# A change to a kernel

A Trainium2 kernel in raw Bass. Each change is traced through the code before it is run; then its result is given, and at the end why.

## The inputs

From the reference program:

~~~python
kernel_name = 'mk_hybrid_d1_jaxref_r8_07c625'
~~~

The reference program's inputs, by name, type and shape:

~~~text
L0_attn_a_x: float32 [16, 256, 128]
L0_attn_a_wq: float32 [128, 128]
L0_attn_a_wk: float32 [128, 128]
L0_attn_a_wv: float32 [128, 128]
L0_attn_b_w_q: float32 [16, 64, 128]
L0_attn_b_w_k: float32 [16, 64, 128]
L0_attn_b_w_v: float32 [16, 64, 128]
L0_attn_b_w_o: float32 [1024, 128]
L0_ffn_W1: float32 [8, 128, 512]
L0_ffn_b1: float32 [8, 512]
L0_ffn_W2: float32 [8, 512, 128]
L0_ffn_b2: float32 [8, 128]
L0_ffn_Wr: float32 [128, 8]
L0_ffn_br: float32 [8]
~~~

## The kernel

This version passes the check below. Parts that the changes do not touch are left out, as marked.

~~~python
from contextlib import ExitStack
import numpy as np
import concourse.bass as bass
from concourse import mybir
F32 = mybir.dt.float32
F32R = mybir.dt.float32r
BF16 = mybir.dt.bfloat16
I32 = mybir.dt.int32
ALU = mybir.AluOpType
ACT = mybir.ActivationFunctionType
AX = mybir.AxisListType
P = 128
NB, M, D = 16, 256, 128
TPB = M // P
NT = NB * TPB
H, DK = 16, 64
NPAIR = H // 2
E, F = 8, 512
FC = F // P
GROUPS = 2
GB = NB // GROUPS
GT = GB * TPB
NJ = GT + E - 1
NL = GROUPS * NJ
DI = D + 1
NONE = GT * P
W1W = F + FC
# ... lines 28 to 34 stand in the diff
XCHUNKS = ((0, 4), (4, NJ))
C_ID, C_UP, C_ONE = 0, P, 2 * P
C_ZERO, C_MASK = 3 * P, 4 * P
# ... lines 38 to 43 left out
def ds(i, n=1):
    return bass.ds(i, n)
def fixed(v):
    return isinstance(v, int)
def wait(eng, sem, value):
    if not fixed(value) or value > 0:
        eng.wait_ge(sem, value)
def peeled(body, first, last, n=2):
    for s in range(first, last):
        body(s, s % n)
# ... lines 54 to 59 stand in the diff
    peeled(step, 2 * RING, second, RING)
    peeled(step, second, second + RING, RING)
    peeled(step, second + RING, tail, RING)
    for s in range(tail, NL + 5):
        step(s, s % RING)
        if beside is not None and NL <= s < NL + 4:
# ... lines 66 to 72 stand in the diff
            return ctx.enter_context(nc.sbuf_tensor(name, shape, dt))
        def sem(name):
            return ctx.enter_context(nc.semaphore(name))
        xs_dram = [nc.dram_tensor(f"xs_dram{k}", [P * NJ, DI], F32, kind="Internal").ap() for k in range(4)]
        yt_dram = [nc.dram_tensor(f"yt_dram{k}", [NONE + P * NJ, D], F32, kind="Internal").ap() for k in range(4)]
        X = sb("X", [P, NT, D])
        idle = sb("idle", [P, 512], BF16)
        CST = sb("CST", [P, C_W])
        ident = CST[:, C_ID:C_ID + P]
# ... lines 82 to 90 stand in the diff
        W1S = sb("W1S", [P, E, W1W])
        W2S = sb("W2S", [P, E, W2W])
        WRS = sb("WRS", [P, E])
        BRS = sb("BRS", [P, E])
        LN = {}
        for n in "AFB":
# ... lines 97 to 103 stand in the diff
        TOK = sb("TOK", [P, NT, DI])
        XY = sb("XY", [P, NL, DI])
        lent = XY[:, NJ:NL, :].rearrange("p j d -> p (j d)")
        xs1 = sb("xs1", [P, 2, D])
        w1b1 = sb("w1b1", [P, 2, W1W])
        xnT = sb("xnT", [P, 2, M])
# ... lines 110 to 118 stand in the diff
        nbb, rsb, rib = (sb(n, [P, 4, TPB]) for n in ("nbb", "rsb", "rib"))
        pb = sb("pb", [P, 4, 3 * P])
        pT = sb("pT", [P, 4, 3 * P])
        vb = sb("vb", [P, 2, TPB, H * DK])
        yT = sb("yT", [P, 2, NPAIR, M])
# ... lines 124 to 127 left out
        hT = yflat[:, RING * W2W:RING * W2W + 2 * F].rearrange("p (a c t) -> p a c t", a=2, c=FC)
        fT = sb("fT", [P, 2, M])
        LG = sb("LG", [P, NT, E])
# ... lines 131 to 155 left out
        xsT = pb[:, 3, 0:2 * P].rearrange("p (a t) -> p a t", a=2)
        PS = ctx.enter_context(nc.psum_tensor("PS", [P, 8, 512], F32))
        s_cst, s_x0, s_x1, s_wa, s_wb, s_wr, s_w1, s_w2, s_xs0 = (
# ... lines 159 to 169 stand in the diff
        gathered = [sem(f"gathered{k}") for k in range(4)]
        last_gathered = [sem(f"last_gathered{q}") for q in range(4)]
        s_ids = sem("numbers_in")
        xs_in = [[sem(f"xs_in{k}_{c}") for c in range(len(XCHUNKS))] for k in range(4)]
        returned, lent_returned = [sem(f"returned{k}") for k in range(4)], sem("lent_returned")
        f_in, f_xT_ps, f_xT, f_w, f_h_ps, f_gelu, f_y_ps, f_y = (
            sem("f_" + n) for n in ("in", "xT_ps", "xT", "w", "h_ps", "gelu", "y_ps", "y"))
        b_wh, b_wl = (sem(n) for n in ("b_wh", "b_wl"))
        b_comb, b_xT_ps, b_xT, b_xl, b_v_ps, b_v, b_out_ps, b_x = (
            sem("b_" + n) for n in ("comb", "xT_ps", "xT", "xl", "v_ps", "v", "out_ps", "x"))
        b_qk_ps, b_qk, b_s_ps, b_nb, b_exp, b_rinv, b_p, b_pT_ps, b_pT, b_av, b_y = (
            sem("b_h" + n) for n in ("qk_ps", "qk", "s_ps", "nb", "exp", "rinv", "p", "pT_ps", "pT", "av", "y"))
        dve_waited, pool_waited = sem("dve_waited"), sem("pool_waited")
        x_done, s_out = sem("x_done"), sem("out_stored")
        block = ctx.enter_context(nc.Block())
        @block.sync
        def _(sp):
            xv = x.rearrange("b (t p) d -> p (b t) d", p=P)
# ... lines 188 to 196 stand in the diff
            sp.wait_ge(s_zero, 3)
            for k in range(4):
                sp.dma_start(xs_dram[k].rearrange("(p j) d -> p j d", p=P), XY[:, 0:NJ, :]).then_inc(s_xs0, 16)
            sp.dma_start(W1S[:, :, 0:F], W1.rearrange("e d f -> d e f")).then_inc(s_w1, 16)
            sp.dma_start(W1S[:, :, F:W1W], b1t).then_inc(s_w1, 16)
            for c in range(FC):
                sp.dma_start(W2S[:, :, c * D:(c + 1) * D],
                             W2[:, c * P:(c + 1) * P, :].rearrange("e p d -> p e d")).then_inc(s_w2, 16)
            sp.dma_start(W2S[:, :, FC * D:W2W], b2.rearrange("(a e) d -> a e d", a=1).to_broadcast([P, E, D])
                         ).then_inc(s_w2, 16)
            sp.dma_start(WQKB[:, 0, :], w_q).then_inc(s_wb, 16)
            sp.dma_start(WQKB[:, 1, :], w_k).then_inc(s_wb, 16)
            sp.dma_start(WVB, wv_b).then_inc(s_wb, 16)
            sp.dma_start(WO[:, :, :], w_o.rearrange("(a p) d -> p a d", p=P)).then_inc(s_wb, 16)
            for k in range(4):
                g = k % GROUPS
                xsv = xs_dram[k].rearrange("(p j) d -> p j d", p=P)
                sp.wait_ge(scattered[k], 16 * GT)
                for c, (j0, j1) in enumerate(XCHUNKS):
                    sp.dma_start(XY[:, g * NJ + j0:g * NJ + j1, :], xsv[:, j0:j1, :]).then_inc(xs_in[k][c], 16)
                if k % 2 == 1:
                    for kk in (k - 1, k):
                        sp.wait_ge(returned[kk], 16 * (NJ - LENT if kk == 1 else NJ))
                        if kk == 1:
                            sp.wait_ge(lent_returned, 16 * LENT)
                        ytv = yt_dram[kk][0:NONE, :].rearrange("(t p) d -> p t d", p=P)
                        t0 = GT * (kk % GROUPS)
                        for q in range(4) if kk == 3 else (0,):
                            a, b = (4 * q, 4 * q + 4) if kk == 3 else (0, GT)
                            sp.dma_start(TOK[:, t0 + a:t0 + b, 0:D], ytv[:, a:b, :]).then_inc(
                                last_gathered[q] if kk == 3 else gathered[kk], 16)
            ov = out.rearrange("b (t p) d -> p (b t) d", p=P)
            for q in range(8):
                sp.wait_ge(x_done, q + 1)
                sp.dma_start(ov[:, 4 * q:4 * q + 4, :], X[:, 4 * q:4 * q + 4, :]).then_inc(s_out, 16)
            sp.wait_ge(s_out, 8 * 16)
        @block.gpsimd
        def _(pool):
            nc.gpsimd.memset(XY[:, 0:NJ, 0:D], 0.0).then_inc(s_zero, 1)
            pool.wait_ge(s_ids, 16)
            nc.gpsimd.tensor_copy(XY[:, 0:NJ, D].bitcast(I32), IDS[:, NT:NT + NJ]).then_inc(s_zero, 1)
            nc.gpsimd.tensor_copy(TOK[:, :, D].bitcast(I32), IDS[:, 0:NT]).then_inc(s_zero, 1)
            pool.wait_ge(s_castb, 1)
            def rstd(ln, n, slot):
                pool.wait_ge(ln["s_var"], n + 1)
                nc.gpsimd.tensor_tensor(ln["rstd"][:, slot, :], ln["var"][:, slot, :], half[:, :],
                                        ALU.pow).then_inc(ln["s_rstd"], 1)
            def scatter(k, t):
                tile = GT * (k % GROUPS) + t
                nc.gpsimd.indirect_dma_start(
                    out=xs_dram[k], out_offset=bass.IndirectOffsetOnAxis(ap=POS[:, tile:tile + 1], axis=0),
# ... lines 248 to 254 stand in the diff
                    if k == 1 and j == LENT:
                        attn_b(0, 0)
                    tile = NJ * (k % GROUPS) + j
                    pool.wait_ge(f_y, NJ * k + j + 1)
                    nc.gpsimd.indirect_dma_start(
                        out=yt_dram[k],
                        out_offset=bass.IndirectOffsetOnAxis(ap=XY[:, tile, D:DI].bitcast(I32), axis=0),
                        in_=XY[:, tile, 0:D], in_offset=None).then_inc(
                            lent_returned if k == 1 and j < LENT else returned[k], 16)
            def attn_a(s, u):
                if has(s - 4):
                    rstd(LN["F"], s - 4, u)
                if has(s):
                    rstd(LN["A"], s, u)
                b = s - 1
                if has(b):
# ... lines 271 to 278 stand in the diff
            for s in range(ROUTE0_AT, NB + 5):
                attn_a(s, s % 2)
                if s == ROUTE0_AT + 2:
# ... lines 282 to 289 left out
            def attn_b(s, u, more=None):
                hb, fb, gb, v = s - 1, s - 2, s - 3, (u + 1) % 2
                for q in range(QUADS):
                    b, t = (hb, q - 1) if q >= 1 else (fb, QUADS - 1)
                    for i in range(4):
                        if has(b):
                            pool.wait_ge(b_rinv, b * H + (4 * t + i + 1))
                            pool.sem_inc(pool_waited)
                            nc.gpsimd.tensor_scalar(pb[:, i, 0:P], pb[:, i, 0:P], rib[:, i, 0:1], 1.0,
                                                    ALU.mult, ALU.mult)
                            nc.gpsimd.tensor_scalar(pb[:, i, P:3 * P], pb[:, i, P:3 * P],
# ... lines 301 to 309 stand in the diff
                        rstd(LN["F"], fb + NB, u)
            def scatter2(h):
                if h == 0:
# ... lines 313 to 329 left out
        def _(act):
            def router_copy(n, slot, bank):
                act.wait_ge(r_xT_ps, n + 1)
                wait(act, r_lg_ps, n - 1)
                nc.scalar.copy(fT[:, slot, :], PS[:, bank, 0:M]).then_inc(r_xT, 1)
            def attn_a(s, u, beside=None):
                v = (u + 1) % 2
# ... lines 337 to 343 stand in the diff
                    router_copy(b, v, 7)
                b = s - 3
                if has(b):
# ... lines 347 to 386 stand in the diff
            def experts(layer):
                n0 = NL * layer
                def ring(j):
                    return n0 if fixed(j) and j < 2 else n0 + (j - 1)
                def step(s, u):
                    w, v = u % 2, (u + 1) % 2
                    j = s - 2
                    if has(j, NL):
                        act.wait_ge(f_xT_ps, n0 + (j + 1))
                        wait(act, f_h_ps, ring(j))
                        nc.scalar.copy(xsT[:, w, :], PS[:, 2 + w, 0:P]).then_inc(f_xT, 1)
                    j = s - 3
                    if has(j, NL):
                        act.wait_ge(f_h_ps, n0 + (j + 1))
                        wait(act, f_y_ps, ring(j))
                        for c in range(FC):
                            last = nc.scalar.activation(hT[:, v, c, :], PS[:, v, c * P:(c + 1) * P], ACT.Gelu,
                                                        bias=w1b1[:, v, F + c:F + c + 1])
# ... lines 405 to 409 left out
            def weight_parts(q):
# ... lines 411 to 413 left out
                nc.scalar.copy(one_pass(WQKh[:, q // 2, c]), WQKB[:, q // 2, c]).then_inc(b_wh, 1)
            def attn_b(s, u, q0=0, q1=QUADS):
                hb, fb, gb, v = s - 1, s - 2, s - 3, (u + 1) % 2
                def exp(b, hh):
# ... lines 418 to 421 left out
                    r, bank = hh % 4, S_BANKS[hh % 4]
                    nc.scalar.activation(pb[:, r, 0:P], PS[:, bank, 0:P], ACT.Exp, bias=nbb[:, r, 0:1],
                                         scale=-1.0, accum_out=rsb[:, r, 0:1])
                    nc.scalar.activation(pb[:, r, P:3 * P], PS[:, bank, P:3 * P], ACT.Exp,
                                         bias=nbb[:, r, 1:2], scale=-1.0,
                                         accum_out=rsb[:, r, 1:2]).then_inc(b_exp, 1)
                def qk_copy(n, i):
                    act.wait_ge(b_qk_ps, n + 1)
                    wait(act, b_s_ps, n - 1)
                    nc.scalar.copy(qk[:, i, :, :].rearrange("p a m -> p (a m)"), PS[:, QK_BANK, :]).then_inc(b_qk, 1)
                def y_copy(b, pair, bank):
# ... lines 433 to 435 left out
                    nc.scalar.copy(yT[:, v if b is hb else u, pair, :], PS[:, bank, 0:M]).then_inc(b_y, 1)
                for q in range(q0, q1):
# ... lines 438 to 448 left out
                    if q == 1 and has(gb):
                        router_copy(gb + NB, v, ONCE_BANK)
                    if q == 3 and has(s):
                        act.wait_ge(b_xT_ps, s + 1)
                        nc.scalar.copy(one_pass(xh[:, u, :]), PS[:, ONCE_BANK, 0:M]).then_inc(b_xT, 1)
                    if has(hb):
                        act.wait_ge(b_v_ps, hb * QUADS + (q + 1))
                        nc.scalar.copy(vb[:, v, :, q * M:(q + 1) * M],
                                       PS[:, V_BANK, :].rearrange("p (t c) -> p t c", t=TPB)).then_inc(b_v, 1)
                    if has(b):
                        exp(b, 4 * t + 3)
# ... lines 460 to 466 left out
            for s in range(ROUTE0_AT - 1, NB + 5):
                attn_a(s, s % 2, (lambda: route(0)) if s == ROUTE0_AT else None)
                if s >= NB + 1:
                    weight_parts(s - (NB + 1))
            nc.scalar.copy(one_pass(WVBh[:, :]), WVB).then_inc(b_wh, 1)
# ... lines 472 to 477 left out
            attn_b(ROUTE2_AT, 1, 1, QUADS)
            peeled(attn_b, 12, 16)
            peeled(attn_b, 16, 19)
# ... lines 481 to 486 stand in the diff
            nc.vector.tensor_copy(onesb[:, :], CST[:, C_ONE:C_ONE + P])
            nc.vector.memset(half[:, :], -0.5).then_inc(s_castb, 1)
            def bn_stats(ln, n, tile, slot):
                dve.sem_inc(dve_waited)
                for i in range(TPB):
                    last = nc.vector.bn_stats(ln["stats"][:, slot, i, :], X[:, ds(tile + i), :])
                last.then_inc(ln["s_stats"], 1)
            def bn_aggr(ln, n, slot):
                dve.wait_ge(ln["s_stats"], n + 1)
                dve.sem_inc(dve_waited)
                for i in range(TPB):
                    last = nc.vector.bn_aggr(ln["mv"][:, slot, i, :], ln["stats"][:, slot, i, :])
                last.then_inc(ln["s_mv"], 1)
            def norm_var(ln, n, slot):
                dve.wait_ge(ln["s_mv"], n + 1)
                nc.vector.tensor_scalar(ln["var"][:, slot, :], ln["mv"][:, slot, :, 1], EPS, None,
                                        ALU.add).then_inc(ln["s_var"], 1)
            def norm_stats(ln, n, tile, slot):
                bn_stats(ln, n, tile, slot)
                bn_aggr(ln, n, slot)
                norm_var(ln, n, slot)
# ... lines 508 to 514 stand in the diff
            def logits(n, tile, bank):
                dve.wait_ge(r_lg_ps, n + 1)
                nc.vector.tensor_tensor(LG[:, ds(tile, TPB), :],
                                        PS[:, bank, M:M + TPB * E].rearrange("p (t e) -> p t e", t=TPB),
                                        BRS[:, None, :].to_broadcast([P, TPB, E]), ALU.add).then_inc(r_lg, 1)
            def attn_a(s, u, parts=()):
                v = (u + 1) % 2
                def part():
                    for _ in parts:
                        return
                if fixed(s) and s == 0:
# ... lines 526 to 548 stand in the diff
                if has(f):
                    bn_aggr(LN["F"], f, u)
                part()
                if has(s):
                    bn_aggr(LN["A"], s, u)
                part()
                if has(f):
                    wait(dve, LN["F"]["s_out"], f - 1)
                    norm_var(LN["F"], f, u)
                part()
                if has(s):
                    norm_var(LN["A"], s, u)
                part()
                if fixed(s) and s == 1:
# ... lines 563 to 573 stand in the diff
                    nc.vector.scalar_tensor_tensor(out=nbF[:, u, :], in0=LN["F"]["mv"][:, u, :, 0], scalar=-1.0,
                                                   in1=LN["F"]["rstd"][:, u, :], op0=ALU.mult,
                                                   op1=ALU.mult).then_inc(s_nbF, 1)
                part()
                b = s - 2
# ... lines 579 to 596 stand in the diff
                        dve.wait_ge(a_xT_ps, s - 1)
                    norm_apply(LN["A"], s, TPB * s, u)
                part()
                b = s - 1
# ... lines 601 to 609 stand in the diff
                t0 = g * GT
                lg = LG[:, t0:t0 + GT, :]
                done = [STEPS * k]
# ... lines 613 to 617 left out
                def over_e(ap):
                    return ap.unsqueeze(2).to_broadcast([P, GT, E])
                dve.wait_ge(r_lg, GB * (k + 1))
                yield from then(nc.vector.reduce_max(r_mx[:, :], lg, AX.X))
                yield from then(nc.vector.tensor_tensor(r_sh[:, :, :], lg, over_e(r_mx[:, :]), ALU.subtract))
                yield from then(nc.vector.tensor_tensor(r_eq[:, :, :], lg, over_e(r_mx[:, :]), ALU.is_equal))
                e8 = CST[:, C_E8:C_E8 + E]
                yield from then(nc.vector.tensor_tensor(r_eq[:, :, :], r_eq[:, :, :], e8[:, None, :].to_broadcast([P, GT, E]),
                                             ALU.mult))
                yield from then(nc.vector.reduce_max(r_best[:, :], r_eq[:, :, :], AX.X))
                yield from then(nc.vector.tensor_tensor(r_hot[:, :, :].rearrange("p e t -> p t e"),
                                             e8[:, None, :].to_broadcast([P, GT, E]), over_e(r_best[:, :]),
                                             ALU.is_equal))
                dve.wait_ge(r_exp, k + 1)
                yield from then(nc.vector.reduce_sum(r_den[:, :], r_ex[:, :, :], AX.X))
                yield from then(nc.vector.reciprocal(GATE[:, t0:t0 + GT], r_den[:, :]))
# ... lines 634 to 638 left out
                yield from then(nc.vector.tensor_tensor_scan(r_inc[:, :, :].rearrange("p e t -> p (e t)"),
                                                  CST[:, C_SCAN:C_SCAN + E * GT], tot, 0.0, ALU.mult, ALU.add))
# ... lines 641 to 667 left out
            def experts(layer):
# ... lines 669 to 671 left out
                def step(s, u):
# ... lines 673 to 676 left out
                    if has(j, NL):
                        n = n0 + j
                        dve.wait_ge(f_y_ps, n + 1)
                        nc.vector.tensor_tensor(XY[:, ds(j), 0:D], PS[:, 6 + v, 0:D],
                                                w2b2[:, (u - 5) % RING, FC * D:W2W], ALU.add).then_inc(f_y, 1)
                    j = s - 2
                    if has(j, NL):
# ... lines 684 to 691 left out
                        nc.vector.tensor_copy(w2b2[:, (u - 2) % RING, :], W2S[:, ds(e), :]).then_inc(f_w, 1)
                    j = s
                    if has(j, NL):
# ... lines 695 to 699 left out
                        nc.vector.tensor_copy(xs1[:, w, :], XY[:, ds(j), 0:D]).then_inc(f_in, 1)
# ... lines 701 to 720 left out
            def attn_b(s, u, q0=0, q1=QUADS, parts=(), so_many=(0, 0, 0, 0)):
                hb, fb, gb, v = s - 1, s - 2, s - 3, (u + 1) % 2
# ... lines 723 to 731 left out
                def reciprocal(b, hh):
                    cnt = b * H + hh
                    dve.wait_ge(b_exp, cnt + 1)
                    wait(dve, b_p, cnt - 3)
                    nc.vector.reciprocal(rib[:, hh % 4, :], rsb[:, hh % 4, :]).then_inc(b_rinv, 1)
                def pT_copy(b, hh, bank):
                    dve.wait_ge(b_pT_ps, b * H + (hh + 1))
                    wait(dve, b_av, b * NPAIR + (hh // 2 - 1))
                    nc.vector.tensor_copy(pT[:, hh % 4, :], PS[:, bank, 0:3 * P]).then_inc(b_pT, 1)
# ... lines 741 to 745 left out
                for q in range(q0, q1):
# ... lines 747 to 771 left out
                    if q == 2 and has(fb):
# ... lines 773 to 775 left out
                        nc.vector.tensor_tensor(X[:, ds(TPB * fb, TPB), :],
                                                PS[:, OUT_BANK, 0:TPB * D].rearrange("p (t d) -> p t d", t=TPB),
                                                X[:, ds(TPB * fb, TPB), :], ALU.add).then_inc(b_x, 1)
                    if has(b):
                        reciprocal(b, 4 * t + 2)
# ... lines 781 to 787 left out
                    if q == 2 and has(gb):
                        logits(gb + NB, TPB * gb, ONCE_BANK)
                    if q == 3 and has(s):
                        dve.wait_ge(b_xT, s + 1)
                        nc.vector.tensor_tensor(one_pass(xl[:, u, :]), PS[:, ONCE_BANK, 0:M], xh[:, u, :],
                                                ALU.subtract).then_inc(b_xl, 1)
                    if q == 0 and has(s):
                        if fixed(s) and s in (0, GB):
# ... lines 796 to 802 stand in the diff
                        bn_stats(LN["B"], s, TPB * s, u)
                        bn_aggr(LN["B"], s, u)
                        norm_var(LN["B"], s, u)
                    if q == 2 and has(s):
                        wait(dve, b_xT_ps, s - 1)
                        norm_apply(LN["B"], s, TPB * s, u)
                    if q == 3 and has(fb):
                        dve.wait_ge(b_x, fb + 1)
                        bn_stats(LN["F"], fb + NB, TPB * fb, u)
                        bn_aggr(LN["F"], fb + NB, u)
                        norm_var(LN["F"], fb + NB, u)
                    part(left)
                    if has(b):
                        reciprocal(b, 4 * t + 3)
# ... lines 817 to 821 left out
            for s in range(ROUTE0_AT - 1, NB + 5):
# ... lines 823 to 826 left out
                if s >= NB + 1:
                    weight_parts(s - (NB + 1))
# ... lines 829 to 848 left out
        def _(pe):
            mm, tr = nc.tensor.matmul, nc.tensor.transpose
            def split(ps, lhs, rhs):
                mm(ps, one_pass(lhs[0]), one_pass(rhs[0]), start=True, stop=False)
                mm(ps, one_pass(lhs[0]), one_pass(rhs[1]), start=False, stop=False)
                return mm(ps, one_pass(lhs[1]), one_pass(rhs[0]), start=False, stop=True)
# ... lines 855 to 864 stand in the diff
                for i in range(TPB):
                    last = mm(PS[:, bank, M + i * E:M + (i + 1) * E], fT[:, slot, i * P:(i + 1) * P], WRS[:, :],
                              start=True, stop=True)
                last.then_inc(r_lg_ps, 1)
            def attn_a(s, u, beside=None):
                v = (u + 1) % 2
                b = s - 1
                if has(b):
                    pe.wait_ge(LN["A"]["s_out"], b + 1)
                    wait(pe, a_xT, b)
                    for i in range(TPB):
                        last = tr(PS[:, 4, i * P:(i + 1) * P], LN["A"]["out"][:, v, i, :], ident)
                    last.then_inc(a_xT_ps, 1)
                b = s - 5
                if has(b):
# ... lines 880 to 886 stand in the diff
                    wait(pe, a_pT, b)
                    for kc in range(TPB):
                        for i in range(TPB):
# ... lines 890 to 913 stand in the diff
                if has(b):
                    router(b, v, 7)
                if beside is not None:
                    beside()
                b = s - 3
                if has(b):
                    pe.wait_ge(a_pT, b + 1)
                    pe.wait_ge(a_v, b + 1)
# ... lines 922 to 937 stand in the diff
                hot = r_hot[:, :, :].rearrange("p e t -> p (e t)")
                mm(PS[:, bank, c0:c0 + E * GT], upperb[:, :], hot, start=True, stop=True)
                mm(PS[:, bank, c0 + E * GT:c0 + 2 * E * GT], onesb[:, :], hot, start=True,
                   stop=True).then_inc(r_pre_ps, 1)
            def experts(layer):
# ... lines 943 to 945 left out
                def step(s, u):
                    v, w, r = (u + 1) % 2, u % 2, u % RING
                    j = s - 1
                    if has(j, NL):
# ... lines 950 to 952 left out
                        tr(PS[:, 2 + v, 0:P], xs1[:, v, :], ident).then_inc(f_xT_ps, 1)
                    j = s - 3
                    if has(j, NL):
# ... lines 956 to 959 left out
                        for c in range(FC):
                            last = mm(PS[:, v, c * P:(c + 1) * P], w1b1[:, v, c * P:(c + 1) * P], xsT[:, v, :],
# ... lines 962 to 981 left out
            def attn_b(s, u, q0=0, q1=QUADS):
                hb, fb, gb, v = s - 1, s - 2, s - 3, (u + 1) % 2
# ... lines 984 to 1001 left out
                def scores(n, half):
# ... lines 1003 to 1010 left out
                for q in range(q0, q1):
# ... lines 1012 to 1015 left out
                    if has(bb):
                        wait(pe, b_y, bb * NPAIR + pair)
                        transposes(bb, 2 * pair, T_BANK)
                        pe.wait_ge(b_v, hb * QUADS + q if has(hb) else NB * QUADS)
# ... lines 1020 to 1026 left out
                    ob, k0, slot = (hb, 0, v) if q == 3 else (fb, 2 * q + 2, u)
                    if has(ob):
# ... lines 1029 to 1033 left out
                        for k in (k0, k0 + 1):
                            for i in range(TPB):
                                last = mm(PS[:, OUT_BANK, i * D:(i + 1) * D], yT[:, slot, k, i * P:(i + 1) * P],
# ... lines 1037 to 1044 left out
                    if has(hb):
                        wait(pe, b_v, hb * QUADS + q)
                        for i in range(TPB):
                            last = split(PS[:, V_BANK, i * M:(i + 1) * M], [a[:, i * P:(i + 1) * P] for a in x_],
                                         [w_[:, q * M:(q + 1) * M] for w_ in (WVBh, WVBl)])
# ... lines 1050 to 1052 left out
                    if has(b):
                        transposes(b, 4 * t, S_BANKS[0])
                    if q in (1, 2, 3) and has(b):
# ... lines 1056 to 1062 stand in the diff
                            keep_clock((11, 10)[s - (NB + 1)], T_BANK)
                    if q == 3 and has(s):
                        pe.wait_ge(LN["B"]["s_out"], s + 1)
                        for i in range(TPB):
                            last = tr(PS[:, ONCE_BANK, i * P:(i + 1) * P], LN["B"]["out"][:, u, i, :], ident)
# ... lines 1068 to 1079 left out
                    if has(hb):
                        if q == 1 and has(gb):
                            pe.wait_ge(r_xT, gb + (NB + 1))
                        if q == 2 and has(gb):
                            pe.wait_ge(r_lg, gb + (NB + 1))
                        if q == 3 and has(s):
                            pe.wait_ge(b_xl, s + 1)
                        scores(n, 0)
                        scores(n, 1)
# ... lines 1089 to 1094 left out
            for s in range(ROUTE0_AT - 1, NB + 5):
                attn_a(s, s % 2, (lambda: route(0)) if s == ROUTE0_AT else None)
                if s >= NB + 2:
                    keep_clock((7, 10, 10)[s - (NB + 2)], 4)
# ... lines 1099 to 1112 left out
ROUTE_PLACES = ((4, M), (5, 0), (6, M), (5, 0))
STEP_BEHIND = ((22, 26, 28), (4, 8, 12, 16, 20, 24, 28))
SCATTER_PACE = (tuple(2 + t for t in range(GT)), tuple(7 + 3 * t // 4 for t in range(GT)))
_OUT = (NB, M, D)
def tables():
# ... lines 1118 to 1127 stand in the diff
    cst[:, C_UP:C_UP + P] = r[:, None] < r[None, :]
    cst[:, C_ONE:C_ONE + P] = 1.0
    cst[:, C_ZERO:C_ZERO + P] = 0.0
    cst[:, C_MASK:C_MASK + P] = np.where(r[:, None] < r[None, :], MASKED, 0.0)
# ... lines 1132 to 1152 stand in the diff
        "wv_b": a["attn_b_w_v"].reshape(H * DK, D).T,
        "w_o": a["attn_b_w_o"],
        "W1": a["ffn_W1"],
        "b1t": a["ffn_b1"].reshape(E, FC, P).transpose(2, 0, 1),
        "W2": a["ffn_W2"],
        "b2": a["ffn_b2"],
        "Wr": a["ffn_Wr"],
        "br": a["ffn_br"],
        "cst": cst,
    }
    arrays = {f"in_{n}": np.ascontiguousarray(v) for n, v in arrays.items()}
# ... lines 1164 to 1167 left out
    build(nc, *args, out)
    r = _run(nc, [arrays], core_ids=[0])
    return r.results[0]["out_dram"]
~~~

## The check

Each version is built for the chip and then run in the instruction-level simulator with its race detector on. The run must end, and the outputs must be finite and agree with the reference within bounds. A version can fail by a data race, a semaphore race, a deadlock, NaN or inf, wrong values, a read of memory that it has not written, or a refusal by the build. The simulator fills memory that was never written with NaN and refuses most reads of bytes that still belong to an earlier tile.

## Change 1, to the kernel above

~~~diff
--- before.py
+++ after.py
@@ -28,7 +28,6 @@
 W2W = FC * D + D
 RING = 4
 EPS = 1e-5
-SCALE_A = float(1.0 / np.sqrt(np.float32(D)))
 SCALE_B = float(1.0 / np.sqrt(np.float32(DK)))
 MASKED, HIGHEST = -3.0e38, 3.4e38
 LENT = 20
@@ -54,6 +53,8 @@
 QUADS = NPAIR // 2
 S_BANKS, T_BANK, QK_BANK, OUT_BANK, V_BANK = (0, 1, 2, 3), 4, 5, 6, 7
 ONCE_BANK = S_BANKS[1]
+def by_halves(ap):
+    return ap.rearrange("p (t w h c) -> p t w h c", t=TPB, w=2, h=2)
 def expert_steps(eng, step, first=0, beside=None):
     second, tail = NJ // RING * RING, NL // RING * RING
     peeled(step, first, 2 * RING, RING)
@@ -66,7 +67,7 @@
             beside(s - NL)
 def has(b, n=NB):
     return not fixed(b) or 0 <= b < n
-def build(nc, ids, x, wqk_a, wv_a, rope, w_q, w_k, wv_b, w_o, W1, b1t, W2, b2, Wr, br, cst, out):
+def build(nc, ids, x, wqkv_a, rope, w_q, w_k, wv_b, w_o, W1, b1t, W2, b2, Wr, br, cst, out):
     ctx = ExitStack()
     with ctx:
         def sb(name, shape, dt=F32):
@@ -82,9 +83,8 @@
         upperb = sb("upperb", [P, P], BF16)
         onesb = sb("onesb", [P, P], BF16)
         half = sb("half", [P, TPB])
-        WQK = sb("WQK", [P, 4, D])
-        WVA = sb("WVA", [P, D])
-        ROPE = sb("ROPE", [P, 2, 2 * M])
+        WQKV = sb("WQKV", [P, 3 * D])
+        ROPE = sb("ROPE", [P, 3, TPB, D // 2])
         WQKh, WQKl = (sb(n, [P, 2, H * DK]) for n in ("WQKh", "WQKl"))
         WVBh, WVBl = (sb(n, [P, H * DK]) for n in ("WVBh", "WVBl"))
         WO = sb("WO", [P, NPAIR, D])
@@ -97,7 +97,7 @@
             LN[n] = {
                 "stats": sb(f"stats{n}", [P, 2, TPB, 6]), "mv": sb(f"mv{n}", [P, 2, TPB, 2]),
                 "var": sb(f"var{n}", [P, 2, TPB]), "rstd": sb(f"rstd{n}", [P, 2, TPB]),
-                "out": LN["A"]["out"] if n == "B" else sb(f"ln{n}", [P, 2, TPB, D]),
+                "out": LN["A"]["out"] if n == "B" else None if n == "F" else sb(f"ln{n}", [P, 2, TPB, D]),
                 "s_stats": sem(f"ln{n}_stats"), "s_mv": sem(f"ln{n}_mv"), "s_var": sem(f"ln{n}_var"),
                 "s_rstd": sem(f"ln{n}_rstd"), "s_out": sem(f"ln{n}_out"),
             }
@@ -110,9 +110,10 @@
         rot = w1b1[:, :, 0:2 * M]
         qks = lent[:, 4 * TPB * M:4 * TPB * M + 2 * M]
         qk = sb("qk", [P, 2, 2, M])
-        va = sb("va", [P, 2, TPB, D])
+        qkn, qkT = qk[:, 0].rearrange("p a m -> p (a m)"), qk[:, 1]
+        va = sb("va", [P, 2, TPB, D + 1])
         nbF = sb("nbF", [P, 2, TPB])
-        mxa, nba, rsa, ria = (sb(n, [P, 2, TPB]) for n in ("mxa", "nba", "rsa", "ria"))
+        nba, ria = (sb(n, [P, 2, TPB]) for n in ("nba", "ria"))
         pa = lent[:, 0:2 * TPB * M].rearrange("p (a b m) -> p a b m", a=2, b=TPB)
         pTa = lent[:, 2 * TPB * M:4 * TPB * M].rearrange("p (a b m) -> p a b m", a=2, b=TPB)
         xh, xl = (sb(n, [P, 2, M]) for n in ("xh", "xl"))
@@ -159,11 +160,11 @@
             sem(n) for n in ("cst_in", "x_first_in", "x_rest_in", "w_attn_a_in", "w_attn_b_in", "w_router_in",
                              "w1_in", "w2_in", "xs_zeroed"))
         s_castb, s_zero, s_idle = sem("consts_cast"), sem("zeros_set"), sem("idle_set")
-        (a_xT_ps, a_xT, a_qk_ps, a_qks, a_sin, a_rot, a_rope, a_v_ps, a_v, a_scores, a_max, a_nb, a_exp, a_rinv, a_pT_ps, a_pT,
+        (a_xT_ps, a_xT, a_qkv_ps, a_qks, a_sin, a_rot, a_rope, a_qkT_ps, a_qkT, a_v, a_scores, a_nb, a_exp, a_rinv, a_pT_ps, a_pT,
          a_out_ps, a_x) = (sem("a_" + n) for n in (
-             "xT_ps", "xT", "qk_ps", "qks", "sin", "rot", "rope", "v_ps", "v", "scores", "max", "nb", "exp", "rinv", "pT_ps", "pT",
-             "out_ps", "x"))
-        r_xT_ps, r_xT, r_tok, r_lg_ps, r_lg = (sem("r_" + n) for n in ("xT_ps", "xT", "tok", "lg_ps", "lg"))
+             "xT_ps", "xT", "qkv_ps", "qks", "sin", "rot", "rope", "qkT_ps", "qkT", "v", "scores", "nb", "exp", "rinv", "pT_ps",
+             "pT", "out_ps", "x"))
+        r_xT_ps, r_xT, r_lg_ps, r_lg = (sem("r_" + n) for n in ("xT_ps", "xT", "lg_ps", "lg"))
         s_nbF = sem("lnF_shift")
         r_step, r_exp, r_pre_ps = (sem("r_" + n) for n in ("step", "exp", "pre_ps"))
         scattered = [sem(f"scattered{k}") for k in range(4)]
@@ -188,9 +189,8 @@
             sp.dma_start(CST[:, :], cst).then_inc(s_cst, 16)
             sp.dma_start(IDS[:, :], ids).then_inc(s_ids, 16)
             sp.dma_start(X[:, 0:4, :], xv[:, 0:4, :]).then_inc(s_x0, 16)
-            sp.dma_start(WQK[:, :, :], wqk_a).then_inc(s_wa, 16)
-            sp.dma_start(ROPE[:, :, :], rope).then_inc(s_wa, 16)
-            sp.dma_start(WVA[:, :], wv_a).then_inc(s_wa, 16)
+            sp.dma_start(WQKV[:, :], wqkv_a).then_inc(s_wa, 16)
+            sp.dma_start(ROPE[:, :, :, :], rope).then_inc(s_wa, 16)
             sp.dma_start(WRS[:, :], Wr).then_inc(s_wr, 16)
             sp.dma_start(BRS[:, :], br.rearrange("(a e) -> a e", a=1).to_broadcast([P, E])).then_inc(s_wr, 16)
             sp.dma_start(X[:, 4:NT, :], xv[:, 4:NT, :]).then_inc(s_x1, 16)
@@ -248,7 +248,7 @@
                     in_=TOK[:, tile, :], in_offset=None).then_inc(scattered[k], 16)
             def before_scatters(k):
                 pool.wait_ge(r_step, STEPS * (k + 1))
-                pool.wait_ge(r_tok, GB * (k + 1))
+                pool.wait_ge(LN["F"]["s_out"], GB * (k + 1))
                 pool.wait_ge(s_xs0, 64)
             def give_back(k):
                 for j in range(NJ):
@@ -271,8 +271,12 @@
                     pool.wait_ge(a_qks, b + 1)
                     wait(pool, a_rope, b)
                     if fixed(b) and b == 0:
-                        pool.wait_ge(s_wa, 48)
-                    nc.gpsimd.tensor_tensor(rot[:, 1, :], qks[:, :], ROPE[:, 1, :], ALU.mult).then_inc(a_sin, 1)
+                        pool.wait_ge(s_wa, 32)
+                    for h in range(2):
+                        last = nc.gpsimd.tensor_tensor(by_halves(rot[:, 1, :])[:, :, :, h, :],
+                                                       by_halves(qks)[:, :, :, 1 - h, :],
+                                                       ROPE[:, 1 + h, :, None, :].to_broadcast([P, TPB, 2, D // 2]), ALU.mult)
+                    last.then_inc(a_sin, 1)
             peeled(attn_a, 0, 8)
             peeled(attn_a, 8, ROUTE0_AT - 1)
             attn_a(ROUTE0_AT - 1, 0)
@@ -301,9 +305,6 @@
                                                     rib[:, i, 1:2], 1.0, ALU.mult, ALU.mult).then_inc(b_p, 1)
                         if more is not None:
                             more(4 * q + i)
-                    if q == 0 and has(gb):
-                        pool.wait_ge(LN["F"]["s_out"], gb + (NB + 1))
-                        nc.gpsimd.tensor_copy(TOK[:, ds(TPB * gb, TPB), 0:D], LN["F"]["out"][:, v, :, :]).then_inc(r_tok, 1)
                     if q == 1 and has(s):
                         rstd(LN["B"], s, u)
                     if q == 3 and has(fb):
@@ -337,7 +338,7 @@
                 b = s - 1
                 if has(b):
                     act.wait_ge(a_xT_ps, b + 1)
-                    wait(act, a_v_ps, b - 1)
+                    wait(act, a_qkv_ps, b - 1)
                     nc.scalar.copy(xnT[:, v, :], PS[:, 4, 0:M]).then_inc(a_xT, 1)
                 b = s - 5
                 if has(b):
@@ -347,40 +348,38 @@
                     act.wait_ge(a_pT_ps, b + 1)
                     wait(act, a_out_ps, b - 1)
                     nc.scalar.copy(pTa[:, v, :, :], PS[:, 3, :].rearrange("p (t m) -> p t m", t=TPB)).then_inc(a_pT, 1)
+                b = s - 2
+                if has(b):
+                    act.wait_ge(a_qkT_ps, b + 1)
+                    wait(act, a_scores, b)
+                    nc.scalar.copy(qkT.rearrange("p w m -> p (w m)"), PS[:, 5, :]).then_inc(a_qkT, 1)
                 b = s - 1
                 if has(b):
-                    act.wait_ge(a_qk_ps, b + 1)
+                    act.wait_ge(a_qkv_ps, b + 1)
                     wait(act, a_sin, b)
-                    nc.scalar.copy(qks[:, :], PS[:, 1, :]).then_inc(a_qks, 1)
+                    wait(act, a_rot, b)
+                    nc.scalar.copy(qks.rearrange("p (t c) -> p t c", t=TPB), PS[:, 0:TPB, 0:2 * D]).then_inc(a_qks, 1)
                 if beside is not None:
                     beside()
                 b = s - 4
                 if has(b):
                     act.wait_ge(s_nbF, b + 1)
-                    wait(act, r_xT_ps, b - 1)
                     for i in range(TPB):
-                        last = nc.scalar.activation(LN["F"]["out"][:, u, i, :], X[:, ds(TPB * b + i), :], ACT.Identity,
+                        last = nc.scalar.activation(TOK[:, TPB * b + i, 0:D], X[:, ds(TPB * b + i), :], ACT.Identity,
                                                     bias=nbF[:, u, i:i + 1], scale=LN["F"]["rstd"][:, u, i:i + 1])
                     last.then_inc(LN["F"]["s_out"], 1)
-                b = s - 5
-                if has(b):
-                    act.wait_ge(LN["F"]["s_out"], b + 1)
-                    nc.scalar.copy(TOK[:, ds(TPB * b, TPB), 0:D], LN["F"]["out"][:, v, :, :]).then_inc(r_tok, 1)
                 b = s - 2
                 if has(b):
                     act.wait_ge(a_nb, b + 1)
                     wait(act, a_pT_ps, b - 1)
-                    wait(act, a_rinv, b - 1)
                     for i in range(TPB):
                         last = nc.scalar.activation(pa[:, u, i, :], PS[:, 2, i * M:(i + 1) * M], ACT.Exp,
-                                                    bias=nba[:, u, i:i + 1], scale=SCALE_A,
-                                                    accum_out=rsa[:, u, i:i + 1])
+                                                    bias=nba[:, u, i:i + 1])
                     last.then_inc(a_exp, 1)
                 b = s - 1
                 if has(b):
-                    act.wait_ge(a_v_ps, b + 1)
                     wait(act, a_out_ps, b - 1)
-                    nc.scalar.copy(va[:, v, :, :], PS[:, 5, 0:TPB * D].rearrange("p (t d) -> p t d", t=TPB)).then_inc(a_v, 1)
+                    nc.scalar.copy(va[:, v, :, 0:D], PS[:, 0:TPB, 2 * D:3 * D]).then_inc(a_v, 1)
             def route(k):
                 act.wait_ge(r_step, STEPS * k + SHIFT_STEP)
                 nc.scalar.activation(r_ex[:, :, :], r_sh[:, :, :], ACT.Exp).then_inc(r_exp, 1)
@@ -481,6 +480,7 @@
             experts(1)
         @block.vector
         def _(dve):
+            nc.vector.memset(va[:, :, :, D:D + 1], 1.0)
             nc.vector.memset(idle[:, :], 0.0).then_inc(s_idle, 1)
             dve.wait_ge(s_cst, 16)
             nc.vector.tensor_copy(upperb[:, :], CST[:, C_UP:C_UP + P])
@@ -508,7 +508,8 @@
             def norm_apply(ln, n, tile, slot):
                 dve.wait_ge(ln["s_rstd"], n + 1)
                 for i in range(TPB):
-                    last = nc.vector.tensor_scalar(ln["out"][:, slot, i, :], X[:, ds(tile + i), :],
+                    to = TOK[:, tile + i, 0:D] if ln is LN["F"] else ln["out"][:, slot, i, :]
+                    last = nc.vector.tensor_scalar(to, X[:, ds(tile + i), :],
                                                    ln["mv"][:, slot, i, 0:1], ln["rstd"][:, slot, i:i + 1],
                                                    ALU.subtract, ALU.mult)
                 last.then_inc(ln["s_out"], 1)
@@ -526,23 +527,20 @@
                     dve.wait_ge(s_x0, 16)
                 if fixed(s) and s == 2:
                     dve.wait_ge(s_x1, 16)
-                b = s - 4
-                if has(b):
-                    dve.wait_ge(a_out_ps, b + 1)
-                    dve.wait_ge(a_rinv, b + 1)
-                    for i in range(TPB):
-                        last = nc.vector.scalar_tensor_tensor(
-                            out=X[:, ds(TPB * b + i), :], in0=PS[:, 6, i * D:(i + 1) * D], scalar=ria[:, u, i:i + 1],
-                            in1=X[:, ds(TPB * b + i), :], op0=ALU.mult, op1=ALU.add)
-                    last.then_inc(a_x, 1)
-                b = s - 3
-                if has(b):
-                    dve.wait_ge(a_exp, b + 1)
-                    nc.vector.reciprocal(ria[:, v, :], rsa[:, v, :]).then_inc(a_rinv, 1)
                 f = s - 4
+                if has(f):
+                    dve.wait_ge(a_out_ps, f + 1)
+                    out_ps = PS[:, 6, 0:TPB * DI].rearrange("p (t d) -> p t d", t=TPB)
+                    nc.vector.reciprocal(ria[:, u, :], out_ps[:, :, D]).then_inc(a_rinv, 1)
                 if has(s):
                     bn_stats(LN["A"], s, TPB * s, u)
                 if has(f):
+                    dve.wait_ge(a_rinv, f + 1)
+                    for i in range(TPB):
+                        last = nc.vector.scalar_tensor_tensor(
+                            out=X[:, ds(TPB * f + i), :], in0=out_ps[:, i, 0:D], scalar=ria[:, u, i:i + 1],
+                            in1=X[:, ds(TPB * f + i), :], op0=ALU.mult, op1=ALU.add)
+                    last.then_inc(a_x, 1)
                     dve.wait_ge(a_x, f + 1)
                     bn_stats(LN["F"], f, TPB * f, u)
                 part()
@@ -563,11 +561,14 @@
                     norm_apply(LN["A"], s, TPB * s, u)
                 b = s - 1
                 if has(b):
-                    dve.wait_ge(a_qk_ps, b + 1)
+                    dve.wait_ge(a_qks, b + 1)
                     if fixed(b) and b == 0:
-                        dve.wait_ge(s_wa, 48)
+                        dve.wait_ge(s_wa, 32)
                     wait(dve, a_rope, b)
-                    nc.vector.tensor_tensor(rot[:, 0, :], PS[:, 0, :], ROPE[:, 0, :], ALU.mult).then_inc(a_rot, 1)
+                    nc.vector.tensor_tensor(rot[:, 0, :].rearrange("p (t g c) -> p t g c", t=TPB, g=4),
+                                            qks.rearrange("p (t g c) -> p t g c", t=TPB, g=4),
+                                            ROPE[:, 0, :, None, :].to_broadcast([P, TPB, 4, D // 2]),
+                                            ALU.mult).then_inc(a_rot, 1)
                 part()
                 if has(f):
                     dve.wait_ge(LN["F"]["s_rstd"], f + 1)
@@ -579,18 +580,14 @@
                 if has(b):
                     dve.wait_ge(a_scores, b + 1)
                     wait(dve, a_exp, b - 1)
-                    nc.vector.reduce_max(mxa[:, u, :], PS[:, 2, :].rearrange("p (t m) -> p t m", t=TPB),
-                                         AX.X).then_inc(a_max, 1)
+                    nc.vector.reduce_max(nba[:, u, :], PS[:, 2, :].rearrange("p (t m) -> p t m", t=TPB),
+                                         AX.X, negate=True).then_inc(a_nb, 1)
                 part()
                 b = s - 5
                 if has(b):
                     if fixed(b) and b == 0:
                         dve.wait_ge(s_wr, 32)
                     logits(b, TPB * b, 7)
-                b = s - 2
-                if has(b):
-                    dve.wait_ge(a_max, b + 1)
-                    nc.vector.tensor_scalar(nba[:, u, :], mxa[:, u, :], -SCALE_A, None, ALU.mult).then_inc(a_nb, 1)
                 part()
                 if has(s) and not (fixed(s) and s == 1):
                     if not fixed(s) or s >= 2:
@@ -601,9 +598,8 @@
                 if has(b):
                     dve.wait_ge(a_rot, b + 1)
                     dve.wait_ge(a_sin, b + 1)
-                    wait(dve, a_scores, b - 1)
-                    nc.vector.tensor_tensor(qk[:, v, :, :].rearrange("p a m -> p (a m)"), rot[:, 0, :], rot[:, 1, :],
-                                            ALU.add).then_inc(a_rope, 1)
+                    wait(dve, a_qkT_ps, b)
+                    nc.vector.tensor_tensor(qkn, rot[:, 0, :], rot[:, 1, :], ALU.add).then_inc(a_rope, 1)
                 part()
             def route(k):
                 g = k % GROUPS
@@ -796,7 +792,6 @@
                             dve.wait_ge(gathered[s // GB], 16)
                         combine(TPB * s, b_comb)
                     if q == 0 and has(gb):
-                        dve.wait_ge(r_tok, gb + (NB - 1))
                         norm_apply(LN["F"], gb + NB, TPB * gb, v)
                     if q == 1 and has(s):
                         dve.wait_ge(b_comb, s + 1)
@@ -855,10 +850,10 @@
             def keep_clock(n, bank):
                 for _ in range(n):
                     mm(PS[:, bank, :], idle[:, 0:P], idle[:, :], start=True, stop=True)
-            def router_T(n, slot, bank):
+            def router_T(n, bank):
                 pe.wait_ge(LN["F"]["s_out"], n + 1)
                 for i in range(TPB):
-                    last = tr(PS[:, bank, i * P:(i + 1) * P], LN["F"]["out"][:, slot, i, :], ident)
+                    last = tr(PS[:, bank, i * P:(i + 1) * P], TOK[:, TPB * (n % NB) + i, 0:D], ident)
                 last.then_inc(r_xT_ps, 1)
             def router(n, slot, bank):
                 pe.wait_ge(r_xT, n + 1)
@@ -880,7 +875,7 @@
                     if fixed(b) and b == 0:
                         pe.wait_ge(s_wr, 32)
                     wait(pe, r_lg, b)
-                    router_T(b, v, 7)
+                    router_T(b, 7)
                 b = s - 3
                 if has(b):
                     pe.wait_ge(a_exp, b + 1)
@@ -890,24 +885,30 @@
                             last = tr(PS[:, 3, kc * M + i * P:kc * M + (i + 1) * P],
                                       pa[:, v, i, kc * P:(kc + 1) * P], ident)
                     last.then_inc(a_pT_ps, 1)
+                b = s - 2
+                if has(b):
+                    pe.wait_ge(a_rope, b + 1)
+                    wait(pe, a_qkT, b)
+                    for i in range(TPB):
+                        for w in range(2):
+                            last = tr(PS[:, 5, w * M + i * P:w * M + (i + 1) * P], qkn[:, (2 * i + w) * D:(2 * i + w + 1) * D],
+                                      ident)
+                    last.then_inc(a_qkT_ps, 1)
                 b = s - 1
                 if has(b):
                     if fixed(b) and b == 0:
-                        pe.wait_ge(s_wa, 48)
+                        pe.wait_ge(s_wa, 32)
                     pe.wait_ge(a_xT, b + 1)
-                    wait(pe, a_rot, b)
-                    wait(pe, a_qks, b)
-                    for i in range(2):
-                        for w in range(2):
-                            last = mm(PS[:, i, w * M:(w + 1) * M], WQK[:, 2 * w + i, :], xnT[:, v, :],
-                                      start=True, stop=True)
-                    last.then_inc(a_qk_ps, 1)
+                    wait(pe, a_v, b)
+                    for i in range(TPB):
+                        last = mm(PS[:, i, 0:3 * D], xnT[:, v, i * P:(i + 1) * P], WQKV[:, :], start=True, stop=True)
+                    last.then_inc(a_qkv_ps, 1)
                 b = s - 2
                 if has(b):
-                    pe.wait_ge(a_rope, b + 1)
+                    pe.wait_ge(a_qkT, b + 1)
                     wait(pe, a_exp, b)
                     for i in range(TPB):
-                        last = mm(PS[:, 2, i * M:(i + 1) * M], qk[:, u, 0, i * P:(i + 1) * P], qk[:, u, 1, :],
+                        last = mm(PS[:, 2, i * M:(i + 1) * M], qkT[:, 0, i * P:(i + 1) * P], qkT[:, 1, :],
                                   start=True, stop=True)
                     last.then_inc(a_scores, 1)
                 b = s - 5
@@ -922,16 +923,9 @@
                     wait(pe, a_x, b)
                     for i in range(TPB):
                         for kc in range(TPB):
-                            last = mm(PS[:, 6, i * D:(i + 1) * D], pTa[:, v, kc, i * P:(i + 1) * P],
+                            last = mm(PS[:, 6, i * DI:(i + 1) * DI], pTa[:, v, kc, i * P:(i + 1) * P],
                                       va[:, v, kc, :], start=kc == 0, stop=kc == TPB - 1)
                     last.then_inc(a_out_ps, 1)
-                b = s - 1
-                if has(b):
-                    wait(pe, a_v, b)
-                    for i in range(TPB):
-                        last = mm(PS[:, 5, i * D:(i + 1) * D], xnT[:, v, i * P:(i + 1) * P], WVA[:, :],
-                                  start=True, stop=True)
-                    last.then_inc(a_v_ps, 1)
             def route(k):
                 bank, c0 = ROUTE_PLACES[k]
                 pe.wait_ge(r_step, STEPS * k + HOT_STEP)
@@ -1056,7 +1050,7 @@
                         pe.wait_ge(b_exp, b * H + (4 * t + 2))
                     if q == 1 and has(gb):
                         wait(pe, r_lg, gb + NB)
-                        router_T(gb + NB, v, ONCE_BANK)
+                        router_T(gb + NB, ONCE_BANK)
                     if q == 2 and has(gb):
                         router(gb + NB, v, ONCE_BANK)
                         if fixed(s) and s >= NB + 1:
@@ -1118,10 +1112,9 @@
     i = np.arange(D // 2, dtype=np.float32)
     theta = np.power(np.float32(10000.0), (np.float32(-2.0) * (i - np.float32(1.0)) / np.float32(D)).astype(np.float32))
     ang = (np.arange(M, dtype=np.float32)[:, None] * theta[None, :].astype(np.float32)).astype(np.float32)
-    cos, sin = np.cos(ang).T, np.sin(ang).T
-    rope = np.zeros((P, 2, 2, M), np.float32)
-    rope[0::2, 0], rope[1::2, 0] = cos[:, None, :], cos[:, None, :]
-    rope[0::2, 1], rope[1::2, 1] = sin[:, None, :], -sin[:, None, :]
+    cos, sin = np.cos(ang), np.sin(ang)
+    rope = np.stack([cos, sin, -sin]) * np.float32(D) ** np.float32(-0.25)
+    rope = rope.reshape(3, TPB, P, D // 2).transpose(2, 0, 1, 3).astype(np.float32)
     cst = np.zeros((P, C_W), np.float32)
     r = np.arange(P)
     cst[:, C_ID:C_ID + P] = np.eye(P)
@@ -1132,21 +1125,19 @@
     cst[:, C_E8:C_E8 + E] = E - np.arange(E)
     cst[:, C_SCAN:C_SCAN + E * GT] = (np.arange(E * GT) % GT != 0)
     cst[:, C_TILE:C_TILE + NJ * E] = np.arange(NJ * E) // E
-    return rope.reshape(P, 2, 2 * M), cst
+    return rope, cst
 def kernel(**inputs):
     import concourse.bacc as _bacc
     from concourse.bass_utils import run_bass_kernel_spmd as _run
     a = {n.replace("L0_", ""): np.asarray(v) for n, v in inputs.items()}
-    swap = np.arange(D) ^ 1
-    wq, wk = a["attn_a_wq"].T, a["attn_a_wk"].T
+    halves = np.concatenate([np.arange(0, D, 2), np.arange(1, D, 2)])
     rope, cst = tables()
     ids = np.concatenate([np.arange(NT)[None, :] % GT * P + np.arange(P)[:, None],
                           NONE + np.arange(P * NJ).reshape(P, NJ)], axis=1).astype(np.int32)
     arrays = {
         "ids": ids,
         "x": a["attn_a_x"],
-        "wqk_a": np.stack([wq, wq[:, swap], wk, wk[:, swap]], axis=1),
-        "wv_a": a["attn_a_wv"].T,
+        "wqkv_a": np.concatenate([a["attn_a_wq"].T[:, halves], a["attn_a_wk"].T[:, halves], a["attn_a_wv"].T], axis=1),
         "rope": rope,
         "w_q": a["attn_b_w_q"].reshape(H * DK, D).T,
         "w_k": a["attn_b_w_k"].reshape(H * DK, D).T,
~~~

### Trace

1. The hunks in order.
   - Constants and signature: `SCALE_A` goes, `by_halves` arrives, `wqkv_a` replaces two inputs.
   - Buffers: `WQKV` [128,384], `ROPE` [128,3,2,64], no `out` tile for LN "F", `qkn`/`qkT` as the halves of `qk`, `va` one column wider, `mxa` and `rsa` gone.
   - Semaphores: `a_qkv_ps`, `a_qkT_ps`, `a_qkT` arrive; `a_qk_ps`, `a_v_ps`, `a_max`, `r_tok` go.
   - SP: two `s_wa` loads instead of three.
   - Pool: `before_scatters` waits on LN F `s_out`; the sine product becomes two instructions; the `TOK` copy goes.
   - ACT: `qkT` copy from bank 5, `qks` and `va` from banks 0-1, LN F written into `TOK`.
   - DVE: ones memset, reciprocal of a PSUM column, cosine product from `qks`, negated max, `qkn`.
   - PE: transposes into bank 5, one 384-column product per tile, 129-column output, router from `TOK`.
   - Host: tables and weights.

2. Names and sizes. The a_ tuple has 18 targets and 18 strings; the r_ tuple has 4 and 4. `lent` holds 23*129 = 2967 floats, and `qks` ends at 2048+512 = 2560. The `DI`-wide output ends at column 258 of 512, and 384 columns fit a bank. `WQKV`, `ROPE` and the lost `lnF` shrink SBUF. The three printed `s_wa` waits (Pool, DVE, PE) become 32, matching two loads.

3. Rotation values. Columns per tile are q-even, q-odd, k-even, k-odd, 64 each. Pool writes half h from half 1-h times `ROPE[:, 1 + h]`: even gets odd*sin, odd gets even*(-sin). The old table put sin on even rows and -sin on odd rows against swapped columns. Cosine multiplies all four groups. The factor 128^-0.25 on both q and k gives 128^-0.5 in the product, replacing `SCALE_A`. The common even/odd permutation leaves the dot product unchanged. Values agree.

4. Does PE overwrite banks 0-1 too early? It does `wait(pe, a_v, b)` before batch b. `a_v` is raised by ACT after reading columns 256:384 of both banks, and the `a_qks` copy precedes it on ACT, a strict FIFO per the Trainium skill's PSUM page. For b=1, `a_v`>=1 means both reads of batch 0 are over. DVE no longer reads these banks, so no two-engine reads collide there. The same skill notes that one instruction may read several PSUM banks. Ordered.

5. `qks` and `rot`. ACT rewrites `qks` for b after `a_sin`>=b and `a_rot`>=b, so both readers of b-1 are done. Pool and DVE read after `a_qks`>=b+1 and write the `rot` halves only after `a_rope`>=b, when the preceding add has consumed them. Pool's single increment sits on the second product; each core runs its own share in order, and completion needs all eight cores.

6. `qkn`, bank 5, `qkT`, all single copies. DVE writes `qkn` after `wait(dve, a_qkT_ps, b)`; PE transposes after `a_rope`>=b+1 and `wait(pe, a_qkT, b)`; ACT copies after `a_qkT_ps`>=b+1 and `wait(act, a_scores, b)`; scores wait `a_qkT`>=b+1. With b=5: `qkn` waits for five transposes, bank 5 for five copies, `qkT` for five score products. Every reuse has its reader's count.

7. Do these waits form a cycle? Take s=6.
   - PE transposes batch 4, needing the rope add DVE made at the end of step 5, then multiplies batch 5.
   - ACT copies batch 4 to `qkT` (needing scores of batch 3, PE step 5), then `qks` of batch 5.
   - DVE blocks on `a_qks`>=6, but only after `norm_var` for A and F, so Pool's rstd calls are satisfied first.
   - DVE's final add needs `a_qkT_ps`>=5, met by PE before its product.
   - ACT's `va` copy needs `a_out_ps`>=4, batch 3, PE's last item of step 6, which needs `a_pT`>=4 and `a_x`>=3; ACT and DVE raise both earlier in the step.

   At s=1 the nonpositive counts vanish. At s=20 only router work for batch 15 remains, fed by `s_out`=16 from step 19. No cycle.

8. Who writes the ones column before PE reads it? `nc.vector.memset(va[:, :, :, D:D + 1], 1.0)` carries no increment, but it is DVE's first instruction. PE's first use of `va` follows `LN["A"]["s_out"]`, raised later by the in-order DVE. ACT's copy touches 0:D only. Initialised and ordered.

9. Output and denominator. Groups i=0 and i=1 share bank 6, but both kc products of one finish before the next `start`, so clearing written-bits costs no partial sum. DVE takes `out_ps[:, :, D]` after `a_out_ps`>=f+1, and the pointer scalar `ria` is read only after `a_rinv`>=f+1, closing the stale same-engine read the Trainium skill's VectorE page warns of. PE rewrites bank 6 after `a_x`>=b. `nba` reuse is held by `a_exp`>=b-1; exp with the negated maximum matches the old bias. The printed lines do not show the `negate` argument elsewhere, a small residual doubt.

10. `TOK` written directly. In layer 0, ACT writes distinct tiles 2b, 2b+1 columns 0:D; Pool owns column D. `before_scatters(0)` needs `s_out`>=8 and k=1 needs 16, exactly the ACT counts. DVE's increments 17-32 come after the layer-0 gather, which itself follows scatter 1, so no count is met by the other engine. In layer 1, `norm_apply` for gb=s-3 writes tiles whose combine has been waited on through `b_comb`. PE reads `TOK` after `s_out`>=n+1, and later gathers follow `returned`, which follows PE's expert work. Dropping `r_tok` leaves no uncovered reader.

11. Aliases at the phase change. `lent` is overwritten after `scattered[1]`, which needs `s_out`>=16; that follows DVE's nbF of batch 15, after its last `qks` read and after `a_x` for batch 15. Banks 0-1 pass to the experts behind `f_xT`, an ACT event later than `a_v`. Bank 5 passes to route 1 after PE already saw `a_qkT`=16.

12. Operand forms. The widest product has three free dimensions (tile, group, 64) with a zero step. GpSimd reads `qks`, `ROPE` and writes `rot`, all SBUF. PE reads only SBUF. LN F's `None` tile has no printed user left.

13. Weighing: every suspicion closes on printed lines. The riskiest new access is the single-copy `qkn`/bank 5/`qkT` chain, closed by `wait(dve, a_qkT_ps, b)`, `wait(pe, a_qkT, b)` and `wait(act, a_scores, b)`. The forecast is that the version passes, with the builder's acceptance of `negate` and of the broadcasts as the remaining doubt.

Verdict before the run: it passes the check (chance of passing: 87 in 100).

### Result

The version passed the check.

## Why change 1 passed

A near version failed with a data race:

~~~text
PsumBankConflict: PSUM bank conflict (core 0): DVE READ(PS) and the earlier Activation READ(PS) both use PSUM bank 0, partitions 0-31, and nothing orders them: the earlier instruction is Activation instruction #3 and engine DVE is only synchronized with Activation instructions through #1.
Prior Instruction I-1950 : ACT TensorCopy out=[dt.float32@va_set:[[516, 128], [129, 2], [1, 128]]] in=[dt.float32@PS_set+256:[[4096, 128], [512, 2], [1, 128]]]  update:S[a_v]++1
[cut]
~~~

From that version to this one:

~~~diff
--- before.py
+++ after.py
@@ -358,4 +358,5 @@
                     act.wait_ge(a_qkv_ps, b + 1)
                     wait(act, a_sin, b)
+                    wait(act, a_rot, b)
                     nc.scalar.copy(qks.rearrange("p (t c) -> p t c", t=TPB), PS[:, 0:TPB, 0:2 * D]).then_inc(a_qks, 1)
                 if beside is not None:
@@ -561,10 +562,10 @@
                 b = s - 1
                 if has(b):
-                    dve.wait_ge(a_qkv_ps, b + 1)
+                    dve.wait_ge(a_qks, b + 1)
                     if fixed(b) and b == 0:
                         dve.wait_ge(s_wa, 32)
                     wait(dve, a_rope, b)
                     nc.vector.tensor_tensor(rot[:, 0, :].rearrange("p (t g c) -> p t g c", t=TPB, g=4),
-                                            PS[:, 0:TPB, 0:2 * D].rearrange("p t (g c) -> p t g c", g=4),
+                                            qks.rearrange("p (t g c) -> p t g c", t=TPB, g=4),
                                             ROPE[:, 0, :, None, :].to_broadcast([P, TPB, 4, D // 2]),
                                             ALU.mult).then_inc(a_rot, 1)
@@ -899,5 +900,4 @@
                         pe.wait_ge(s_wa, 32)
                     pe.wait_ge(a_xT, b + 1)
-                    wait(pe, a_rot, b)
                     wait(pe, a_v, b)
                     for i in range(TPB):
~~~

The rule comes from the Trainium skill's PSUM page and the message: two engines may not use one bank and quadrant at once, two reads included.

`PS[:, i, 0:3 * D]` now puts q, k and v of one tile in one bank, so the two places read for q/k and for v share banks 0 and 1. The earlier kernel kept them apart: DVE read bank 0, ACT copied bank 1, and v lay in bank 5. In `attn_a` of the passing version only ACT reads banks 0 and 1. It copies q/k to `qks`, and DVE starts with `dve.wait_ge(a_qks, b + 1)` and takes its input from that SBUF copy.

The near version let DVE start on `dve.wait_ge(a_qkv_ps, b + 1)` and read `PS[:, 0:TPB, 0:2 * D]`. The prior access named, I-1950, is ACT's `va` copy from `PS_set+256`, which updates `a_v`. Nothing ordered DVE against it, although the columns are disjoint.

Moving the read creates a new hazard on `qks`, which `wait(act, a_rot, b)` closes. PE may drop `wait(pe, a_rot, b)`, since `wait(pe, a_v, b)` covers the last reader: the `va` copy follows the `qks` copy on ACT's in-order queue.

The trace in hindsight. The forecast was right. Step 4 decided it: it noted that DVE no longer reads banks 0 and 1 and that `a_v` covers both ACT reads; step 5 supplied the `a_rot` guard on `qks`. The run shows no finding false, but step 13 overstates when it says that every suspicion closes on printed lines: in step 11, PE's wait on `f_xT` and the calls of `before_scatters` and of `route(1)` stand in left-out lines. The run settles the doubts left in steps 9 and 13: the build accepted `negate=True` and the zero-step broadcasts. Behaviour on a chip was not run. The finding that decided the forecast, in steps 4 and 5, rests on printed lines.

To carry over. When a change packs several matmul results into one PSUM bank, list every engine that reads that bank, disjoint columns included, and find the semaphore that orders each pair. When a reader is moved to an SBUF copy, check that the copy's next write waits for that reader.
